# Overlapping column-filter halves with a fold, re-staggered first-phase gate work, and a variance-to-rsqrt path that reads PSUM directly on ScalarE

A Trainium2 kernel in raw Bass, reviewed for correctness before it was run.

## The reference

~~~python
import numpy as np
import jax
import jax.numpy as jnp
def _softmax(x, axis=-1):
    return jax.nn.softmax(x, axis=axis)
def _gelu(x):
    return jax.nn.gelu(x, approximate=True)
def _silu(x):
    return jax.nn.silu(x)
def _sigmoid(x):
    return jax.nn.sigmoid(x)
def _layernorm(x, axis=-1, eps=1e-5):
    m = jnp.mean(x, axis=axis, keepdims=True)
    v = jnp.var(x, axis=axis, keepdims=True)
    return (x - m) / jnp.sqrt(v + eps)
def _scatter_add(tgt, idx, src, axis=0):
    return tgt.at[idx].add(src)
def _segment_sum(src, seg, n):
    return jax.ops.segment_sum(src, seg, n)
kernel_name = 'mk_conv_seq_d1_conv_nchw64_c0af1e'
def setup_inputs(seed: int = 0):
    np.random.seed(seed)
    _w = jnp.asarray
    def _rec_inputs():
        import jax
        import jax.numpy as jnp
        _gk = jax.random.key(seed)
        x = -0.000125 + 0.9999 * jax.random.normal(jax.random.fold_in(_gk, 1), (2, 64, 512, 512), jnp.float32)
        return x
    x = _rec_inputs()
    def _L0_conv_setup():
        import jax, jax.numpy as jnp
        import numpy as np
        from jax import lax
        _REC_LO = np.array([0.23037781330885523, 0.7148465705525415, 0.6308807679295904, -0.02798376941698385, -0.18703481171888114, 0.030841381835986965, 0.032883011666982945, -0.010597401784997278], dtype=np.float32)
        _DEC_LO = _REC_LO[::-1].copy()
        _DEC_HI = (_REC_LO * np.array([-1.0, 1.0] * 4, dtype=np.float32)).copy()
        _FLEN = 8
        _K = 0.1
        _LN_EPS = 1e-05
        def _dwt_last(x):
            pad = [(0, 0)] * (x.ndim - 1) + [(_FLEN - 1, _FLEN - 1)]
            xe = jnp.pad(x, pad, mode='symmetric')[..., 1:]
            L = xe.shape[-1]
            lhs = xe.reshape(-1, 1, L)
            rhs = jnp.stack([jnp.asarray(_DEC_LO[::-1]), jnp.asarray(_DEC_HI[::-1])])[:, None, :]
            y = lax.conv_general_dilated(lhs, rhs, window_strides=(2,), padding='VALID')
            y = y.reshape(x.shape[:-1] + (2, y.shape[-1]))
            return (y[..., 0, :], y[..., 1, :])
        def _dwt_axis(x, axis):
            x = jnp.swapaxes(x, axis, -1)
            a, d = _dwt_last(x)
            return (jnp.swapaxes(a, axis, -1), jnp.swapaxes(d, axis, -1))
        key = jax.random.key(seed)
        k1, k2, k3 = jax.random.split(key, 3)
        B, C, H, W = (2, 64, 512, 512)
        x = jax.random.normal(k1, (B, C, H, W), dtype=jnp.float32)
        conv_w = jax.random.normal(k2, (C, C), dtype=jnp.float32) * (1.0 / np.sqrt(C))
        conv_b = jax.random.normal(k3, (C,), dtype=jnp.float32) * 0.01
        ln_w = jnp.ones((C,), dtype=jnp.float32)
        ln_b = jnp.zeros((C,), dtype=jnp.float32)
        return {'x': x, 'conv_w': conv_w, 'conv_b': conv_b, 'ln_w': ln_w, 'ln_b': ln_b}
    _L0_conv_all = _L0_conv_setup()
    _L0_conv_in = {k: v for k, v in _L0_conv_all.items() if k in ('conv_w', 'conv_b', 'ln_w', 'ln_b', )}
    del _L0_conv_all
    return {
        "x": x,
        "L0_conv_conv_w": _L0_conv_in["conv_w"],
        "L0_conv_conv_b": _L0_conv_in["conv_b"],
        "L0_conv_ln_w": _L0_conv_in["ln_w"],
        "L0_conv_ln_b": _L0_conv_in["ln_b"],
    }
def reference(x, L0_conv_conv_w, L0_conv_conv_b, L0_conv_ln_w, L0_conv_ln_b):
    import jax
    import jax.numpy as jnp
    def _L0_conv_ref(x, conv_w, conv_b, ln_w, ln_b):
        import jax, jax.numpy as jnp
        import numpy as np
        from jax import lax
        _REC_LO = np.array([0.23037781330885523, 0.7148465705525415, 0.6308807679295904, -0.02798376941698385, -0.18703481171888114, 0.030841381835986965, 0.032883011666982945, -0.010597401784997278], dtype=np.float32)
        _DEC_LO = _REC_LO[::-1].copy()
        _DEC_HI = (_REC_LO * np.array([-1.0, 1.0] * 4, dtype=np.float32)).copy()
        _FLEN = 8
        _K = 0.1
        _LN_EPS = 1e-05
        def _dwt_last(x):
            pad = [(0, 0)] * (x.ndim - 1) + [(_FLEN - 1, _FLEN - 1)]
            xe = jnp.pad(x, pad, mode='symmetric')[..., 1:]
            L = xe.shape[-1]
            lhs = xe.reshape(-1, 1, L)
            rhs = jnp.stack([jnp.asarray(_DEC_LO[::-1]), jnp.asarray(_DEC_HI[::-1])])[:, None, :]
            y = lax.conv_general_dilated(lhs, rhs, window_strides=(2,), padding='VALID')
            y = y.reshape(x.shape[:-1] + (2, y.shape[-1]))
            return (y[..., 0, :], y[..., 1, :])
        def _dwt_axis(x, axis):
            x = jnp.swapaxes(x, axis, -1)
            a, d = _dwt_last(x)
            return (jnp.swapaxes(a, axis, -1), jnp.swapaxes(d, axis, -1))
        B, C, H, W = x.shape
        aW, dW = _dwt_last(x)
        _, u_LH = _dwt_axis(aW, -2)
        u_HL, _ = _dwt_axis(dW, -2)
        gm = jnp.sqrt(u_LH ** 2 + u_HL ** 2 + 1e-08)
        g = 1.0 / (1.0 + gm ** 2 / _K ** 2)
        up = lambda t: jax.image.resize(t, (B, C, H, W), method='linear')
        u_k = x + up(g * u_LH) + up(g * u_HL)
        y = jnp.einsum('bchw,oc->bohw', u_k, conv_w) + conv_b[None, :, None, None]
        t = jnp.moveaxis(y, 1, -1)
        mu = jnp.mean(t, axis=-1, keepdims=True)
        var = jnp.mean((t - mu) ** 2, axis=-1, keepdims=True)
        t = (t - mu) / jnp.sqrt(var + _LN_EPS) * ln_w + ln_b
        return jnp.moveaxis(jax.nn.relu(t), -1, 1)
    def _gn(v, G=32, eps=1e-5):
        B_, C_, H_, W_ = v.shape
        g = v.reshape(B_, G, C_ // G, H_, W_)
        m = jnp.mean(g, axis=(2, 3, 4), keepdims=True)
        s = jnp.var(g, axis=(2, 3, 4), keepdims=True)
        return ((g - m) / jnp.sqrt(s + eps)).reshape(v.shape)
    def _ln_c(v, eps=1e-6):
        m = jnp.mean(v, axis=1, keepdims=True)
        s = jnp.var(v, axis=1, keepdims=True)
        return (v - m) / jnp.sqrt(s + eps)
    def _ln_t(v, eps=1e-5):
        m = jnp.mean(v, axis=-1, keepdims=True)
        s = jnp.var(v, axis=-1, keepdims=True)
        return (v - m) / jnp.sqrt(s + eps)
    def _to_tokens(v):
        B_, C_, H_, W_ = v.shape
        return v.reshape(B_, C_, H_ * W_).transpose(0, 2, 1)
    def _from_tokens(t, like):
        B_, C_, H_, W_ = like.shape
        return t.transpose(0, 2, 1).reshape(B_, C_, H_, W_)
    x = _L0_conv_ref(x, L0_conv_conv_w, L0_conv_conv_b, L0_conv_ln_w, L0_conv_ln_b)
    return x
_drawn_inputs = setup_inputs
def setup_inputs(seed=0):
    import zlib
    import numpy as np
    out = dict(_drawn_inputs(seed))
    spreads = {'L0_conv_ln_w': (1.0, 0.2), 'L0_conv_ln_b': (0.0, 0.1)}
    factors = {'L0_conv_conv_b': 5.937}
    for name, (base, spread) in spreads.items():
        noise = np.random.default_rng([zlib.crc32(name.encode()), seed]).standard_normal(out[name].shape)
        drawn = base * np.exp(spread * noise) if base else spread * noise
        out[name] = jnp.asarray(drawn.astype(out[name].dtype))
    for name, factor in factors.items():
        out[name] = (out[name] * factor).astype(out[name].dtype)
    return out
~~~

## The kernel before

This version passed the check below.

~~~python
from contextlib import ExitStack
import concourse.bass as bass
from concourse import mybir
import numpy as np
F32 = mybir.dt.float32
F32R = mybir.dt.float32r
ALU = mybir.AluOpType
ACT = mybir.ActivationFunctionType
AX = mybir.AxisListType
B, C, H, W = 2, 64, 512, 512
P = 128
NIMG = B * C
TAPS = 8
L = (H + TAPS - 1) // 2
NB = H // P
BW = P // 2 + 3
SPLIT = P
K_GATE = 0.1
LN_EPS = 1e-5
GATE_ONE = 1.0 + 1e-8 / K_GATE ** 2
MB = 88
MSTART = [0, MB, L - MB]
MPAD = L + 2
SEG = [(0, 172), (172, 170), (342, 170)]
SEGLOW = [0, 86, L - MB]
ROWS = 8
RG = ROWS // 2
TPS = B * RG
STEPS = H // ROWS
TRIPS = STEPS // 2
VB = 4
STAT = VB // 2 - 1
LAG = TPS + STAT + 2
def filter_bands():
    lo = np.array([0.23037781330885523, 0.7148465705525415, 0.6308807679295904, -0.02798376941698385,
                   -0.18703481171888114, 0.030841381835986965, 0.032883011666982945,
                   -0.010597401784997278], dtype=np.float32)
    hi = (lo * np.array([-1.0, 1.0] * 4, dtype=np.float32))[::-1]
    full = np.zeros((2, L, H), np.float32)
    for f, taps in enumerate((lo, hi)):
        for n in range(L):
            for k in range(TAPS):
                i = 2 * n - (TAPS - 2) + k
                i = -1 - i if i < 0 else 2 * H - 1 - i if i >= H else i
                full[f, n, i] += taps[k]
    bands = np.zeros((P, NB, 2, BW), np.float32)
    for q in range(NB):
        bands[:, q] = full[:, q * BW - 3 * q:q * BW - 3 * q + BW, q * P:(q + 1) * P].transpose(2, 0, 1)
    return bands
def lerp(n):
    s = (n + 0.5) * L / H - 0.5
    i = int(np.floor(s))
    f = s - i
    return i, (0.0 if i < 0 else 1.0 if i + 1 >= L else 1.0 - f), (1.0 if i < 0 else 0.0 if i + 1 >= L else f)
def column_upsampler():
    up = np.zeros((MB, W), np.float32)
    for (w0, n), low in zip(SEG, SEGLOW):
        for w in range(w0, w0 + n):
            i, a, b = lerp(w)
            for k, v in ((i, a), (i + 1, b)):
                if v:
                    up[k - low, w] = v
    return up
def row_weights():
    f = np.zeros((C, 2, H), np.float32)
    for h in range(H):
        _, a, b = lerp(h)
        f[:, 0, h], f[:, 1, h] = -a, -b
    return f.reshape(P, H)
def selectors():
    p = np.arange(P)
    parity = (p[:, None] % 2 == np.arange(2)[None]).astype(np.float32)
    mean = np.zeros((P, TPS // VB, P // VB), np.float32)
    spread = np.zeros((P, TPS, P), np.float32)
    for t in range(TPS):
        mean[p, t // VB, 2 * (t // VB) + p % 2] = 1.0 / C
        spread[P // VB * (t % VB) + 2 * (t // VB) + p % 2, t, p] = 1.0
    return parity, mean, spread
def build(nc, x, conv_wt, conv_b, ln_w, ln_b, c_bands, c_up, c_rows, c_parity, c_mean, c_spread, out):
    m_dram = nc.dram_tensor("m_scratch", (NIMG, MPAD, L), F32, kind="Internal").ap()
    x_img = x.rearrange("b c (q p) w -> (b c) p q w", p=P)
    x_step = x.rearrange("b c (s g r) w -> s b c g (r w)", g=2, r=RG)
    out_step = out.rearrange("b c (s g r) w -> s b c g (r w)", g=2, r=RG)
    with ExitStack() as ctx:
        def sb(name, shape, dt=F32):
            return ctx.enter_context(nc.sbuf_tensor(name, shape, dt))
        def sem(name):
            return ctx.enter_context(nc.semaphore(name))
        bands = sb("bands", [P, NB, 2, BW])
        up_in = sb("up_in", [MB, W])
        up_w = sb("up_w", [MB, W], F32R)
        rows_f = sb("rows_f", [P, H])
        parity = sb("parity", [P, 2])
        mean_sel = sb("mean_sel", [P, TPS // VB, P // VB])
        spread_sel = sb("spread_sel", [P, TPS, P], F32R)
        gate_one = sb("gate_one", [P, 1])
        zero_row = sb("zero_row", [P, L])
        w_t = sb("w_t", [P, C])
        w_cent = sb("w_cent", [P, C])
        w_sum = sb("w_sum", [P, 1])
        w_blk = sb("w_blk", [P, C, 2])
        b_rows = sb("b_rows", [P, C])
        b_sum = sb("b_sum", [P, 1])
        b_col = sb("b_col", [P, 1])
        b_cent = sb("b_cent", [P, 1])
        lnw_col = sb("lnw_col", [P, 1])
        lnb_col = sb("lnb_col", [P, 1])
        hl = sb("hl", [MB, 2, 3, L])
        det = sb("det", [MB, 2, 3, L])
        energy = sb("energy", [MB, 2, 3, L])
        logd = sb("logd", [MB, 3, L])
        rec = sb("rec", [MB, 2, 3, L])
        resid = sb("resid", [MB, 3, L])
        scaled = sb("scaled", [MB, 3, L])
        m_out = sb("m_out", [MB, 2, 3, L])
        x_rows = sb("x_rows", [P, 2, B, RG, W])
        m_rows = sb("m_rows", [P, 2, ROWS, B, L])
        w_rows = sb("w_rows", [P, 2, ROWS, C])
        q_hi = sb("q_hi", [MB, 2, 3, P], F32R)
        q_lo = sb("q_lo", [MB, 2, 3, P], F32R)
        y_sq = sb("y_sq", [P, 2 * VB, W])
        y = sb("y", [P, 2, B, RG, W])
        spread_in = m_rows[:].rearrange("p u r b l -> p (u r b l)")[:, 0:TPS * P].rearrange("p (t m) -> p t m", t=TPS)
        sq = y_sq[:].rearrange("p v w -> p (v w)")[0:MB, 0:2 * 3 * 2 * L].rearrange(
            "p (u k f n) -> p u k f n", u=2, k=3, f=2)
        x_in = y[:].rearrange("p u b r w -> p (u b r w)").rearrange("p (u q w) -> p u q w", u=4, q=NB)[:, 0:2]
        hfilt = x_rows[:].rearrange("p u b r w -> p (u b r w)")[:, 0:4 * NB * L].rearrange(
            "p (u q f n) -> p u q f n", u=2, q=NB, f=2)
        var = sb("var", [P, W])
        lvar = sb("lvar", [P, W])
        r_try = sb("r_try", [P, W])
        vr = sb("vr", [P, W])
        vrr = sb("vrr", [P, W])
        rstd = sb("rstd", [P, W])
        r_hi = sb("r_hi", [P, 2, W], F32R)
        r_lo = sb("r_lo", [P, 2, W], F32R)
        banks = ctx.enter_context(nc.psum_tensor("banks", [P, 8, 512], F32))
        const_in = sem("const_in")
        zero_set = sem("zero_set")
        pads_out = sem("pads_out")
        dve_chain = sem("dve_chain")
        ready = sem("ready")
        x_landed = [sem(f"x_landed{i}") for i in range(2)]
        m_stored = [sem(f"m_stored{i}") for i in range(2)]
        h_done = sem("h_done")
        h_act = sem("h_act")
        h_dve = sem("h_dve")
        w_done = sem("w_done")
        hl_done = sem("hl_done")
        sq_done = sem("sq_done")
        det_done = sem("det_done")
        energy_done = sem("energy_done")
        log_done = sem("log_done")
        rec_done = sem("rec_done")
        resid_done = sem("resid_done")
        scaled_done = sem("scaled_done")
        m_done = sem("m_done")
        xr_landed = [[sem(f"xr_landed{i}{b}") for b in range(B)] for i in range(2)]
        mr_landed = [sem(f"mr_landed{i}") for i in range(2)]
        y_stored = [[sem(f"y_stored{i}{b}") for b in range(B)] for i in range(2)]
        wr_done = sem("wr_done")
        q_done = sem("q_done")
        qhi_done = sem("qhi_done")
        q_copied = sem("q_copied")
        y_done = sem("y_done")
        ysq_done = sem("ysq_done")
        y_copied = sem("y_copied")
        v_done = sem("v_done")
        var_done = sem("var_done")
        lvar_done = sem("lvar_done")
        rtry_done = sem("rtry_done")
        vr_done = sem("vr_done")
        vrr_done = sem("vrr_done")
        rstd_done = sem("rstd_done")
        rhi_done = sem("rhi_done")
        r_done = sem("r_done")
        bc_done = sem("bc_done")
        norm_done = sem("norm_done")
        relu_done = sem("relu_done")
        NCONST = 11
        WREADY = 1
        block = ctx.enter_context(nc.Block())
        def h_bank(col_block):
            return banks[:, 2 * (col_block % 2):2 * (col_block % 2) + 2, :]
        def w_bank(row_block):
            return banks[0:MB, 4 + 2 * (row_block % 2):6 + 2 * (row_block % 2), 0:L]
        def q_bank(t):
            return banks[0:MB, t % 2, 0:3 * P].rearrange("p (s m) -> p s m", s=3)
        def y_bank(t):
            return banks[:, 2 + t % 2, :]
        def v_bank(step):
            return banks[:, 4 + step % 2, :]
        def bc_bank(t):
            return banks[:, 6 + t % 2, :]
        @block.sync
        def _(sp):
            for dst, src in ((bands[:], c_bands), (up_in[:], c_up), (rows_f[:], c_rows), (parity[:], c_parity),
                             (mean_sel[:], c_mean), (spread_in, c_spread)):
                sp.dma_start(dst, src).then_inc(const_in, 16)
            sp.dma_start(w_t[:], bass.AP(conv_wt.tensor, 0, [[C, C], [0, 2], [1, C]])).then_inc(const_in, 16)
            for col, src in ((b_col, conv_b), (lnw_col, ln_w), (lnb_col, ln_b)):
                sp.dma_start(col[:], bass.AP(src.tensor, 0, [[1, C], [0, 2], [1, 1]])).then_inc(const_in, 16)
            sp.dma_start(b_rows[:], bass.AP(conv_b.tensor, 0, [[0, P], [1, C]])).then_inc(const_in, 16)
            sp.wait_ge(zero_set, 1)
            sp.dma_start(m_dram[:, 0, :], zero_row[:]).then_inc(pads_out, 16)
            sp.dma_start(m_dram[:, MPAD - 1, :], zero_row[:]).then_inc(pads_out, 16)
            def load_image(i, u):
                sp.dma_start(x_in[:, u], x_img[i]).then_inc(x_landed[u], 16)
            load_image(0, 0)
            load_image(1, 1)
            with sp.Fori(1, NIMG // 2) as p:
                for u in range(2):
                    sp.wait_ge(h_done, 8 * p + NB * u - NB)
                    load_image(2 * p + u, u)
            def load_step(p, u, first):
                for b in range(B):
                    if not first:
                        sp.wait_ge(y_done, 2 * TPS * p + TPS * u - 2 * TPS + RG * b + RG)
                    sp.dma_start(x_rows[:, u, b].rearrange("p r w -> p (r w)"),
                                 x_step[2 * p + u, b]).then_inc(xr_landed[u][b], 16)
                if not first:
                    sp.wait_ge(q_done, 2 * TPS * p + TPS * u - TPS)
                for r in range(ROWS):
                    h2 = (2 * p + u) * (2 * ROWS) + 2 * r + 1
                    low = (h2 * L + H) // (2 * H)
                    for b in range(B):
                        src = m_dram[b * C:(b + 1) * C, bass.ds(low, 2), :]
                        sp.dma_start(m_rows[:, u, r, b, :], src).then_inc(mr_landed[u], 16)
            sp.wait_ge(pads_out, 32)
            for u in range(2):
                sp.wait_ge(m_stored[u], 3 * 16 * (NIMG // 2))
            for u in range(2):
                load_step(0, u, True)
            with sp.Fori(1, TRIPS) as p:
                for u in range(2):
                    load_step(p, u, False)
        @block.gpsimd
        def _(pool):
            def store_image(i, p, u):
                pool.wait_ge(m_done, 2 * p + u + 1)
                both = m_dram[i, 1:1 + 2 * MB, :].rearrange("(k p) w -> p k w", p=MB)
                pool.dma_start(both, m_out[:, u, 0:2, :]).then_inc(m_stored[u], 16)
                lap = 2 * MB - MSTART[2]
                cut = MB - 80
                pool.dma_start(m_dram[i, 1 + 2 * MB:1 + MSTART[2] + cut, :],
                               m_out[lap:cut, u, 2, :]).then_inc(m_stored[u], 16)
                pool.dma_start(m_dram[i, 1 + MSTART[2] + cut:1 + L, :],
                               m_out[cut:MB, u, 2, :]).then_inc(m_stored[u], 16)
            with pool.Fori(0, NIMG // 2) as p:
                for u in range(2):
                    store_image(2 * p + u, p, u)
            with pool.Fori(0, TRIPS) as p:
                for u in range(2):
                    for b in range(B):
                        pool.wait_ge(relu_done, 2 * TPS * p + TPS * u + RG * b + RG)
                        pool.dma_start(out_step[2 * p + u, b],
                                       y[:, u, b].rearrange("p r w -> p (r w)")).then_inc(y_stored[u][b], 16)
            for u in range(2):
                for b in range(B):
                    pool.wait_ge(y_stored[u][b], 16 * TRIPS)
        @block.tensor
        def _(pe):
            def h_filters(i2, u, first=False):
                pe.wait_ge(x_landed[u], 16 * i2 + 16)
                for q in range(NB):
                    if not (first and q < 2):
                        done = 8 * i2 + NB * u + q - 1
                        pe.wait_ge(h_act, done)
                        pe.wait_ge(h_dve, done)
                    o = h_bank(q)
                    low = o[:, 0, 0:2 * SPLIT].rearrange("p (f n) -> p f n", f=2)
                    high = o[:, 1, 0:2 * (L - SPLIT)].rearrange("p (f n) -> p f n", f=2)
                    def mm(dst, k, rhs, start, stop):
                        return nc.tensor.matmul(dst, x_in[:, u, k, q * P:(q + 1) * P], rhs,
                                                start=start, stop=stop, skip_group_check=True)
                    mm(low[:, :, 0:BW], 0, bands[:, 0], True, False)
                    mm(low[:, :, 64:SPLIT], 1, bands[:, 1, :, 0:64], False, True)
                    mm(high[:, :, 0:3], 1, bands[:, 1, :, 64:BW], True, False)
                    mm(high[:, :, 0:BW], 2, bands[:, 2], False, False)
                    mm(high[:, :, 64:131], 3, bands[:, 3], False, True).then_inc(h_done, 1)
            def w_filters(i2, u, first=False):
                all_copied = 8 * i2 + NB * u + NB
                pe.wait_ge(h_act, all_copied)
                pe.wait_ge(h_dve, all_copied)
                for k in range(3):
                    if not (first and k < 2):
                        done = 6 * i2 + 3 * u + k - 1
                        pe.wait_ge(hl_done, done)
                        pe.wait_ge(det_done, done)
                    o = w_bank(3 * u + k)
                    for f in range(2):
                        for q in range(NB):
                            last = nc.tensor.matmul(o[:, f, 64 * q:64 * q + BW],
                                                    hfilt[:, u, q, 1 - f, MSTART[k]:MSTART[k] + MB],
                                                    bands[:, q, f, :], start=(q == 0), stop=(q == NB - 1),
                                                    skip_group_check=True)
                    last.then_inc(w_done, 1)
            pe.wait_ge(const_in, 16 * NCONST)
            h_filters(0, 0, first=True)
            h_filters(0, 1)
            w_filters(0, 0, first=True)
            h_filters(1, 0)
            w_filters(0, 1)
            with pe.Fori(1, NIMG // 2 - 1) as p:
                h_filters(p, 1)
                w_filters(p, 0)
                h_filters(p + 1, 0)
                w_filters(p, 1)
            h_filters(NIMG // 2 - 1, 1)
            w_filters(NIMG // 2 - 1, 0)
            w_filters(NIMG // 2 - 1, 1)
            def conv_m(p, k):
                p, k = p + k // (2 * TPS), k % (2 * TPS)
                u, t = k // TPS, k % TPS
                b, r = t // RG, t % RG
                if t == 0:
                    pe.wait_ge(mr_landed[u], 16 * ROWS * B * p + 16 * ROWS * B)
                    pe.wait_ge(wr_done, 2 * p + u + 1)
                if not (isinstance(p, int) and p == 0 and k < 2):
                    pe.wait_ge(q_copied, 2 * TPS * p + k - 1)
                o = q_bank(k)
                for s in range(3):
                    cols = o[:, s, :].rearrange("p (c g) -> p g c", g=2)
                    for g in range(2):
                        last = nc.tensor.matmul(cols[:, g, :],
                                                m_rows[:, u, RG * g + r, b, SEGLOW[s]:SEGLOW[s] + MB],
                                                w_rows[:, u, RG * g + r, :], start=True, stop=True)
                last.then_inc(q_done, 1)
            def conv_x(p, k):
                u, t = k // TPS, k % TPS
                b, r = t // RG, t % RG
                if r == 0:
                    pe.wait_ge(xr_landed[u][b], 16 * p + 16)
                if not (isinstance(p, int) and p == 0 and k < 2):
                    pe.wait_ge(y_copied, 2 * TPS * p + k - 1)
                o = y_bank(k)
                nc.tensor.matmul(o, w_blk[:].rearrange("p c g -> p (c g)"), x_rows[:, u, b, r, :],
                                 start=True, stop=False, skip_group_check=True)
                pe.wait_ge(q_copied, 2 * TPS * p + k + 1)
                for s, (w0, n) in enumerate(SEG):
                    for part in (q_hi, q_lo):
                        last = nc.tensor.matmul(o[:, w0:w0 + n], part[:, k % 2, s, :], up_w[:, w0:w0 + n],
                                                start=False, stop=(s == 2 and part is q_lo), skip_group_check=True)
                last.then_inc(y_done, 1)
            def variances(p, k):
                u, v = (k % (2 * TPS)) // TPS, k % TPS // VB
                pe.wait_ge(ysq_done, 2 * TPS * p + k + VB)
                if v == 0 and not (isinstance(p, int) and p == 0):
                    pe.wait_ge(var_done, 2 * p + k // TPS - 1)
                for t in range(VB):
                    rows = slice(P // VB * t, P // VB * (t + 1))
                    last = nc.tensor.matmul(v_bank(u)[rows, :], mean_sel[:, v, :], y_sq[:, (k + t) % (2 * VB), :],
                                            start=(v == 0), stop=(v == TPS // VB - 1))
                last.then_inc(v_done, 1)
            def spread(p, k, first=False):
                u, t = (k % (2 * TPS)) // TPS, k % TPS
                if t == 0:
                    pe.wait_ge(r_done, 2 * p + k // TPS + 1)
                if not (first and k < 2):
                    pe.wait_ge(norm_done, 2 * TPS * p + k - 1)
                nc.tensor.matmul(bc_bank(k), spread_sel[:, t, :], r_hi[:, u, :], start=True, stop=False)
                nc.tensor.matmul(bc_bank(k), spread_sel[:, t, :], r_lo[:, u, :],
                                 start=False, stop=True).then_inc(bc_done, 1)
            def trip(p, first=False, last=False):
                for k in range(2 * TPS):
                    if not (last and k == 2 * TPS - 1):
                        conv_m(p, k + 1)
                    if not (first and k < LAG):
                        spread(p, k - LAG, first)
                    if k % VB == STAT and not (first and k < VB):
                        variances(p, k - STAT - VB)
                    conv_x(p, k)
            pe.wait_ge(ready, WREADY)
            for bank_user in (h_act, h_dve):
                pe.wait_ge(bank_user, NB * NIMG)
            for bank_user in (hl_done, det_done):
                pe.wait_ge(bank_user, 3 * NIMG)
            conv_m(0, 0)
            trip(0, first=True)
            with pe.Fori(1, TRIPS - 1) as p:
                trip(p)
            trip(TRIPS - 1, last=True)
            variances(TRIPS, -VB)
            for k in range(-LAG, 0):
                spread(TRIPS, k)
        @block.scalar
        def _(act):
            nc.scalar.preload_act_table_set("natural_log_exp_and_others")
            act.wait_ge(ready, WREADY)
            def copy_h(i2, u, q):
                act.wait_ge(h_done, 8 * i2 + NB * u + q + 1)
                if q == 0 and not (isinstance(i2, int) and i2 == 0):
                    act.wait_ge(w_done, 6 * i2 + 3 * u - 3)
                nc.scalar.copy(hfilt[:, u, q, :, 0:SPLIT],
                               h_bank(q)[:, 0, 0:2 * SPLIT].rearrange("p (f n) -> p f n", f=2)).then_inc(h_act, 1)
            def squares(i2, u):
                for k in range(3):
                    act.wait_ge(w_done, 6 * i2 + 3 * u + k + 1)
                    if k == 0 and not (isinstance(i2, int) and i2 == 0):
                        act.wait_ge(energy_done, 2 * i2 + u - 1)
                    o = w_bank(3 * u + k)
                    nc.scalar.activation(sq[:, u, k], o, ACT.Square, scale=1.0 / K_GATE).then_inc(sq_done, 1)
                    nc.scalar.copy(hl[:, u, k, :], o[:, 1, :]).then_inc(hl_done, 1)
            def log(i2, u):
                act.wait_ge(energy_done, 2 * i2 + u + 1)
                if not (isinstance(i2, int) and i2 == 0 and u == 0):
                    act.wait_ge(rec_done, 2 * i2 + u)
                nc.scalar.activation(logd[:], energy[:, u], ACT.Ln, bias=gate_one[0:MB, :]).then_inc(log_done, 1)
            def exp(i2, u):
                act.wait_ge(log_done, 2 * i2 + u + 1)
                if not (isinstance(i2, int) and i2 == 0):
                    act.wait_ge(m_done, 2 * i2 + u - 1)
                nc.scalar.activation(rec[:, u], logd[:], ACT.Exp, scale=-1.0).then_inc(rec_done, 1)
            def step(i2, u, before=True, after=True):
                n2, nu = i2 + u, 1 - u
                b2, bu = i2 - 1 + u, 1 - u
                for q in range(NB):
                    if after:
                        copy_h(n2, nu, q)
                    if before and q == 0:
                        log(b2, bu)
                    if before and q == 1:
                        exp(b2, bu)
                squares(i2, u)
            for q in range(NB):
                copy_h(0, 0, q)
            step(0, 0, before=False)
            step(0, 1)
            with act.Fori(1, NIMG // 2 - 1) as p:
                step(p, 0)
                step(p, 1)
            step(NIMG // 2 - 1, 0)
            step(NIMG // 2 - 1, 1, after=False)
            log(NIMG // 2 - 1, 1)
            exp(NIMG // 2 - 1, 1)
            def copy_q(p, k):
                act.wait_ge(q_done, 2 * TPS * p + k + 1)
                if not (isinstance(p, int) and p == 0 and k < 2):
                    act.wait_ge(y_done, 2 * TPS * p + k - 1)
                nc.scalar.copy(q_hi[:, k % 2], q_bank(k)).then_inc(qhi_done, 1)
            def square_y(p, k):
                u, b, r = k // TPS, k % TPS // RG, k % RG
                act.wait_ge(y_copied, 2 * TPS * p + k + 1)
                if k % VB == 0 and not (isinstance(p, int) and p == 0 and k < 2 * VB):
                    act.wait_ge(v_done, 2 * TPS // VB * p + k // VB - 1)
                nc.scalar.activation(y_sq[:, k % (2 * VB), :], y[:, u, b, r, :], ACT.Square).then_inc(ysq_done, 1)
            def first_rsqrt(n, first):
                act.wait_ge(var_done, n + 1)
                if not first:
                    act.wait_ge(rstd_done, n)
                nc.scalar.activation(lvar[:], var[:], ACT.Ln).then_inc(lvar_done, 1)
                act.wait_ge(lvar_done, n + 1)
                nc.scalar.activation(r_try[:], lvar[:], ACT.Exp, scale=-0.5).then_inc(rtry_done, 1)
            def relu(p, k):
                k %= 2 * TPS
                u, b, r = k // TPS, k % TPS // RG, k % RG
                act.wait_ge(norm_done, relu_at(p, k))
                nc.scalar.activation(y[:, u, b, r, :], y[:, u, b, r, :], ACT.Relu, scale=lnw_col[:],
                                     bias=lnb_col[:]).then_inc(relu_done, 1)
            def relu_at(p, k):
                return 2 * TPS * p + k + 1
            def trip(p, first=False, last=False):
                for k in range(2 * TPS):
                    if not (last and k == 2 * TPS - 1):
                        copy_q(p, k + 1)
                    if k % TPS == STAT and not (first and k < TPS):
                        first_rsqrt(2 * p + k // TPS - 1, first and k < 2 * TPS)
                    square_y(p, k)
                    if k >= LAG:
                        relu(p, k - LAG)
                    elif not first:
                        relu(p - 1, k - LAG + 2 * TPS)
            copy_q(0, 0)
            trip(0, first=True)
            with act.Fori(1, TRIPS - 1) as p:
                trip(p)
            trip(TRIPS - 1, last=True)
            first_rsqrt(STEPS - 1, False)
            for k in range(2 * TPS - LAG, 2 * TPS):
                relu(TRIPS - 1, k)
        @block.vector
        def _(dve):
            nc.vector.memset(zero_row[:], 0.0).then_inc(zero_set, 1)
            nc.vector.memset(gate_one[:], GATE_ONE)
            dve.wait_ge(const_in, 16 * NCONST)
            nc.vector.tensor_copy(spread_sel[:], spread_in)
            nc.vector.tensor_copy(up_w[:], up_in[:])
            nc.vector.reduce_sum(w_sum[:], w_t[:], AX.X)
            nc.vector.reduce_sum(b_sum[:], b_rows[:], AX.X).then_inc(dve_chain, 1)
            dve.wait_ge(dve_chain, 1)
            nc.vector.tensor_scalar(w_sum[:], w_sum[:], -1.0 / C, None, ALU.mult)
            nc.vector.tensor_scalar(b_sum[:], b_sum[:], -1.0 / C, None, ALU.mult).then_inc(dve_chain, 1)
            dve.wait_ge(dve_chain, 2)
            nc.vector.tensor_scalar(w_cent[:], w_t[:], w_sum[:], None, ALU.add)
            nc.vector.tensor_scalar(b_cent[:], b_col[:], b_sum[:], None, ALU.add).then_inc(dve_chain, 1)
            dve.wait_ge(dve_chain, 3)
            nc.vector.tensor_tensor(w_blk[:], w_cent[:].unsqueeze(2).to_broadcast([P, C, 2]),
                                    parity[:].unsqueeze(1).to_broadcast([P, C, 2]), ALU.mult).then_inc(ready, 1)
            def copy_h(i2, u, q):
                dve.wait_ge(h_done, 8 * i2 + NB * u + q + 1)
                if q == 0 and not (isinstance(i2, int) and i2 == 0):
                    dve.wait_ge(w_done, 6 * i2 + 3 * u - 3)
                nc.vector.tensor_copy(hfilt[:, u, q, :, SPLIT:L],
                                      h_bank(q)[:, 1, 0:2 * (L - SPLIT)].rearrange("p (f n) -> p f n", f=2)
                                      ).then_inc(h_dve, 1)
            def details(i2, u):
                for k in range(3):
                    dve.wait_ge(hl_done, 6 * i2 + 3 * u + k + 1)
                    if k == 0 and not (isinstance(i2, int) and i2 == 0):
                        dve.wait_ge(scaled_done, 2 * i2 + u - 1)
                    nc.vector.tensor_tensor(det[:, u, k, :], w_bank(3 * u + k)[:, 0, :], hl[:, u, k, :],
                                            ALU.add).then_inc(det_done, 1)
                dve.wait_ge(sq_done, 6 * i2 + 3 * u + 3)
                if not (isinstance(i2, int) and i2 == 0):
                    dve.wait_ge(resid_done, 2 * i2 + u - 1)
                nc.vector.tensor_tensor(energy[:, u], sq[:, u, :, 0, :], sq[:, u, :, 1, :],
                                        ALU.add).then_inc(energy_done, 1)
            def gate(i2, u, part):
                n = 2 * i2 + u + 1
                if part == 0:
                    dve.wait_ge(rec_done, n)
                    nc.vector.scalar_tensor_tensor(resid[:], energy[:, u], GATE_ONE, rec[:, u],
                                                   ALU.add, ALU.mult).then_inc(resid_done, 1)
                if part == 1:
                    dve.wait_ge(resid_done, n)
                    dve.wait_ge(det_done, 3 * n)
                    nc.vector.scalar_tensor_tensor(scaled[:], resid[:], -2.0, det[:, u],
                                                   ALU.add, ALU.mult).then_inc(scaled_done, 1)
                if part == 2:
                    dve.wait_ge(scaled_done, n)
                    if not (isinstance(i2, int) and i2 == 0):
                        dve.wait_ge(m_stored[u], 3 * 16 * i2)
                    nc.vector.tensor_tensor(m_out[:, u], scaled[:], rec[:, u], ALU.mult).then_inc(m_done, 1)
            def step(i2, u, before=True, after=True):
                for q in range(NB):
                    if after:
                        copy_h(i2 + u, 1 - u, q)
                    if before and q >= 1:
                        gate(i2 - 1 + u, 1 - u, q - 1)
                details(i2, u)
            for q in range(NB):
                copy_h(0, 0, q)
            step(0, 0, before=False)
            step(0, 1)
            with dve.Fori(1, NIMG // 2 - 1) as p:
                step(p, 0)
                step(p, 1)
            step(NIMG // 2 - 1, 0)
            step(NIMG // 2 - 1, 1, after=False)
            for part in range(3):
                gate(NIMG // 2 - 1, 1, part)
            def row_weights_of(p, u, first=False):
                if not first:
                    dve.wait_ge(q_done, 2 * TPS * p + TPS * u - TPS)
                f = rows_f[:, bass.ds((2 * p + u) * ROWS, ROWS)]
                nc.vector.tensor_tensor(w_rows[:, u], f.unsqueeze(2).to_broadcast([P, ROWS, C]),
                                        w_cent[:].unsqueeze(1).to_broadcast([P, ROWS, C]),
                                        ALU.mult).then_inc(wr_done, 1)
            def copy_y(p, k):
                u, b, r = k // TPS, k % TPS // RG, k % RG
                dve.wait_ge(y_done, 2 * TPS * p + k + 1)
                if r == 0 and not (isinstance(p, int) and p == 0):
                    dve.wait_ge(y_stored[u][b], 16 * p)
                nc.vector.tensor_scalar(y[:, u, b, r, :], y_bank(k), b_cent[:], None, ALU.add).then_inc(y_copied, 1)
            def split_q(p, k):
                dve.wait_ge(qhi_done, 2 * TPS * p + k + 1)
                if not (isinstance(p, int) and p == 0 and k < 2):
                    dve.wait_ge(y_done, 2 * TPS * p + k - 1)
                nc.vector.tensor_tensor(q_lo[:, k % 2], q_bank(k), q_hi[:, k % 2].bitcast(F32),
                                        ALU.subtract).then_inc(q_copied, 1)
            def read_variance(n, u, first):
                dve.wait_ge(v_done, TPS // VB * n + TPS // VB)
                if not first:
                    dve.wait_ge(vr_done, n)
                nc.vector.tensor_scalar(var[:], v_bank(u), LN_EPS, None, ALU.add).then_inc(var_done, 1)
            def finish_rsqrt(n, p2, u):
                dve.wait_ge(rtry_done, n + 1)
                nc.vector.tensor_tensor(vr[:], var[:], r_try[:], ALU.mult).then_inc(vr_done, 1)
                dve.wait_ge(vr_done, n + 1)
                nc.vector.scalar_tensor_tensor(vrr[:], vr[:], -0.5, r_try[:], ALU.mult, ALU.mult).then_inc(vrr_done, 1)
                dve.wait_ge(vrr_done, n + 1)
                nc.vector.scalar_tensor_tensor(rstd[:], vrr[:], 1.5, r_try[:], ALU.add, ALU.mult).then_inc(rstd_done, 1)
                dve.wait_ge(rstd_done, n + 1)
                if p2 is not None:
                    dve.wait_ge(bc_done, p2)
                nc.vector.tensor_copy(r_hi[:, u, :], rstd[:]).then_inc(rhi_done, 1)
                dve.wait_ge(rhi_done, n + 1)
                nc.vector.tensor_tensor(r_lo[:, u, :], rstd[:], r_hi[:, u, :].bitcast(F32),
                                        ALU.subtract).then_inc(r_done, 1)
            def normalise(p, k):
                u, b, r = k // TPS, k % TPS // RG, k % RG
                dve.wait_ge(bc_done, 2 * TPS * p + k + 1)
                nc.vector.tensor_tensor(y[:, u, b, r, :], bc_bank(k), y[:, u, b, r, :], ALU.mult).then_inc(norm_done, 1)
            def trip(p, first=False, last=False):
                for k in range(2 * TPS):
                    u = k // TPS
                    stats = k % TPS == STAT and not (first and k < TPS)
                    if not (last and k == 2 * TPS - 1):
                        split_q(p, k + 1)
                    if stats:
                        read_variance(2 * p + u - 1, 1 - u, first and u == 1)
                    copy_y(p, k)
                    if k >= LAG:
                        normalise(p, k - LAG)
                    elif not first:
                        normalise(p - 1, k - LAG + 2 * TPS)
                    if stats:
                        free = None if first else 2 * TPS * p + TPS * u - 2 * TPS
                        finish_rsqrt(2 * p + u - 1, free, 1 - u)
                    if k % TPS == STAT + 1 and not (last and u == 1):
                        row_weights_of(p + u, 1 - u, first and u == 0)
            row_weights_of(0, 0, first=True)
            split_q(0, 0)
            trip(0, first=True)
            with dve.Fori(1, TRIPS - 1) as p:
                trip(p)
            trip(TRIPS - 1, last=True)
            read_variance(STEPS - 1, 1, False)
            finish_rsqrt(STEPS - 1, 2 * TPS * TRIPS - 2 * TPS, 1)
            for k in range(2 * TPS - LAG, 2 * TPS):
                normalise(TRIPS - 1, k)
_INS = ['x', 'L0_conv_conv_w', 'L0_conv_conv_b', 'L0_conv_ln_w', 'L0_conv_ln_b']
_OUTS = [((B, C, H, W), 'float32')]
def kernel(**inputs):
    import numpy as _np
    import concourse.bacc as _bacc
    from concourse import mybir as _mybir
    from concourse.bass_utils import run_bass_kernel_spmd as _run
    nc = _bacc.Bacc("TRN2", target_bir_lowering=False, num_devices=1)
    arrays, args = {}, []
    given = [(name, inputs[name]) for name in _INS]
    given[1] = ("conv_w_transposed", _np.asarray(given[1][1]).T)
    parity, mean, spread = selectors()
    given += [("bands", filter_bands()), ("up", column_upsampler()), ("rows", row_weights()),
              ("parity", parity), ("mean", mean), ("spread", spread)]
    for name, a in given:
        a = _np.ascontiguousarray(a)
        arrays[f"in_{name}_dram"] = a
        args.append(nc.dram_tensor(f"in_{name}_dram", a.shape, _mybir.dt.from_np(a.dtype), kind="ExternalInput").ap())
    for i, (shape, dtype) in enumerate(_OUTS):
        dt = _mybir.dt.from_np(_np.dtype(dtype))
        args.append(nc.dram_tensor(f"out_{i}_dram", shape, dt, kind="ExternalOutput").ap())
    build(nc, *args)
    r = _run(nc, [arrays], core_ids=[0])
    got = tuple(r.results[0][f"out_{i}_dram"] for i in range(len(_OUTS)))
    return got[0]
~~~

## The change

The column filter now writes two equal 131-wide halves in two PSUM banks, so each image block needs four uniform matmuls. The three outputs shared by the halves are summed afterwards by one small VectorE add, and the image store skips the unused partial rows. Energies and gate steps are spread over the VectorE loop so that ScalarE and TensorE wait less. In the second phase ScalarE takes the logarithm straight from the variance bank with an epsilon bias, and TensorE issues the variance matmuls earlier, which shortens the chain to the reciprocal square root.

~~~diff
--- before.py
+++ after.py
@@ -13,14 +13,15 @@
 TAPS = 8
 L = (H + TAPS - 1) // 2
 NB = H // P
 BW = P // 2 + 3
-SPLIT = P
+HALF = P + 3
+LAP = 2 * HALF - L
 K_GATE = 0.1
 LN_EPS = 1e-5
 GATE_ONE = 1.0 + 1e-8 / K_GATE ** 2
 MB = 88
-MSTART = [0, MB, L - MB]
+MSTART = [0, MB, 2 * HALF - MB]
 MPAD = L + 2
 SEG = [(0, 172), (172, 170), (342, 170)]
 SEGLOW = [0, 86, L - MB]
 ROWS = 8
@@ -93,8 +94,9 @@
         parity = sb("parity", [P, 2])
         mean_sel = sb("mean_sel", [P, TPS // VB, P // VB])
         spread_sel = sb("spread_sel", [P, TPS, P], F32R)
         gate_one = sb("gate_one", [P, 1])
+        ln_eps = sb("ln_eps", [P, 1])
         zero_row = sb("zero_row", [P, L])
         w_t = sb("w_t", [P, C])
         w_cent = sb("w_cent", [P, C])
         w_sum = sb("w_sum", [P, 1])
@@ -123,9 +125,9 @@
         spread_in = m_rows[:].rearrange("p u r b l -> p (u r b l)")[:, 0:TPS * P].rearrange("p (t m) -> p t m", t=TPS)
         sq = y_sq[:].rearrange("p v w -> p (v w)")[0:MB, 0:2 * 3 * 2 * L].rearrange(
             "p (u k f n) -> p u k f n", u=2, k=3, f=2)
         x_in = y[:].rearrange("p u b r w -> p (u b r w)").rearrange("p (u q w) -> p u q w", u=4, q=NB)[:, 0:2]
-        hfilt = x_rows[:].rearrange("p u b r w -> p (u b r w)")[:, 0:4 * NB * L].rearrange(
+        hfilt = x_rows[:].rearrange("p u b r w -> p (u b r w)")[:, 0:4 * NB * 2 * HALF].rearrange(
             "p (u q f n) -> p u q f n", u=2, q=NB, f=2)
         var = sb("var", [P, W])
         lvar = sb("lvar", [P, W])
         r_try = sb("r_try", [P, W])
@@ -144,8 +146,9 @@
         m_stored = [sem(f"m_stored{i}") for i in range(2)]
         h_done = sem("h_done")
         h_act = sem("h_act")
         h_dve = sem("h_dve")
+        folded = sem("folded")
         w_done = sem("w_done")
         hl_done = sem("hl_done")
         sq_done = sem("sq_done")
         det_done = sem("det_done")
@@ -180,9 +183,10 @@
         NCONST = 11
         WREADY = 1
         block = ctx.enter_context(nc.Block())
         def h_bank(col_block):
-            return banks[:, 2 * (col_block % 2):2 * (col_block % 2) + 2, :]
+            pair = banks[:, 2 * (col_block % 2):2 * (col_block % 2) + 2, 0:2 * HALF]
+            return pair.rearrange("p h (f n) -> p h f n", f=2)
         def w_bank(row_block):
             return banks[0:MB, 4 + 2 * (row_block % 2):6 + 2 * (row_block % 2), 0:L]
         def q_bank(t):
             return banks[0:MB, t % 2, 0:3 * P].rearrange("p (s m) -> p s m", s=3)
@@ -227,9 +231,9 @@
                         src = m_dram[b * C:(b + 1) * C, bass.ds(low, 2), :]
                         sp.dma_start(m_rows[:, u, r, b, :], src).then_inc(mr_landed[u], 16)
             sp.wait_ge(pads_out, 32)
             for u in range(2):
-                sp.wait_ge(m_stored[u], 3 * 16 * (NIMG // 2))
+                sp.wait_ge(m_stored[u], 4 * 16 * (NIMG // 2))
             for u in range(2):
                 load_step(0, u, True)
             with sp.Fori(1, TRIPS) as p:
                 for u in range(2):
@@ -237,16 +241,12 @@
         @block.gpsimd
         def _(pool):
             def store_image(i, p, u):
                 pool.wait_ge(m_done, 2 * p + u + 1)
-                both = m_dram[i, 1:1 + 2 * MB, :].rearrange("(k p) w -> p k w", p=MB)
-                pool.dma_start(both, m_out[:, u, 0:2, :]).then_inc(m_stored[u], 16)
-                lap = 2 * MB - MSTART[2]
-                cut = MB - 80
-                pool.dma_start(m_dram[i, 1 + 2 * MB:1 + MSTART[2] + cut, :],
-                               m_out[lap:cut, u, 2, :]).then_inc(m_stored[u], 16)
-                pool.dma_start(m_dram[i, 1 + MSTART[2] + cut:1 + L, :],
-                               m_out[cut:MB, u, 2, :]).then_inc(m_stored[u], 16)
+                for k, at, rows, n in ((0, 0, MB, 0), (1, 0, P - MB, MB),
+                                       (1, HALF - MB, L - MB - P, P), (2, 0, MB, L - MB)):
+                    pool.dma_start(m_dram[i, 1 + n:1 + n + rows, :],
+                                   m_out[at:at + rows, u, k, :]).then_inc(m_stored[u], 16)
             with pool.Fori(0, NIMG // 2) as p:
                 for u in range(2):
                     store_image(2 * p + u, p, u)
             with pool.Fori(0, TRIPS) as p:
@@ -267,22 +267,16 @@
                         done = 8 * i2 + NB * u + q - 1
                         pe.wait_ge(h_act, done)
                         pe.wait_ge(h_dve, done)
                     o = h_bank(q)
-                    low = o[:, 0, 0:2 * SPLIT].rearrange("p (f n) -> p f n", f=2)
-                    high = o[:, 1, 0:2 * (L - SPLIT)].rearrange("p (f n) -> p f n", f=2)
-                    def mm(dst, k, rhs, start, stop):
-                        return nc.tensor.matmul(dst, x_in[:, u, k, q * P:(q + 1) * P], rhs,
-                                                start=start, stop=stop, skip_group_check=True)
-                    mm(low[:, :, 0:BW], 0, bands[:, 0], True, False)
-                    mm(low[:, :, 64:SPLIT], 1, bands[:, 1, :, 0:64], False, True)
-                    mm(high[:, :, 0:3], 1, bands[:, 1, :, 64:BW], True, False)
-                    mm(high[:, :, 0:BW], 2, bands[:, 2], False, False)
-                    mm(high[:, :, 64:131], 3, bands[:, 3], False, True).then_inc(h_done, 1)
+                    for k in range(NB):
+                        n = 64 * (k % 2)
+                        last = nc.tensor.matmul(o[:, k // 2, :, n:n + BW], x_in[:, u, k, q * P:(q + 1) * P],
+                                                bands[:, k], start=(k % 2 == 0), stop=(k % 2 == 1),
+                                                skip_group_check=True)
+                    last.then_inc(h_done, 1)
             def w_filters(i2, u, first=False):
-                all_copied = 8 * i2 + NB * u + NB
-                pe.wait_ge(h_act, all_copied)
-                pe.wait_ge(h_dve, all_copied)
+                pe.wait_ge(folded, 2 * i2 + u + 1)
                 for k in range(3):
                     if not (first and k < 2):
                         done = 6 * i2 + 3 * u + k - 1
                         pe.wait_ge(hl_done, done)
@@ -362,14 +356,14 @@
                 nc.tensor.matmul(bc_bank(k), spread_sel[:, t, :], r_lo[:, u, :],
                                  start=False, stop=True).then_inc(bc_done, 1)
             def trip(p, first=False, last=False):
                 for k in range(2 * TPS):
+                    if k % VB == STAT and not (first and k < VB):
+                        variances(p, k - STAT - VB)
                     if not (last and k == 2 * TPS - 1):
                         conv_m(p, k + 1)
                     if not (first and k < LAG):
                         spread(p, k - LAG, first)
-                    if k % VB == STAT and not (first and k < VB):
-                        variances(p, k - STAT - VB)
                     conv_x(p, k)
             pe.wait_ge(ready, WREADY)
             for bank_user in (h_act, h_dve):
                 pe.wait_ge(bank_user, NB * NIMG)
@@ -390,10 +384,9 @@
             def copy_h(i2, u, q):
                 act.wait_ge(h_done, 8 * i2 + NB * u + q + 1)
                 if q == 0 and not (isinstance(i2, int) and i2 == 0):
                     act.wait_ge(w_done, 6 * i2 + 3 * u - 3)
-                nc.scalar.copy(hfilt[:, u, q, :, 0:SPLIT],
-                               h_bank(q)[:, 0, 0:2 * SPLIT].rearrange("p (f n) -> p f n", f=2)).then_inc(h_act, 1)
+                nc.scalar.copy(hfilt[:, u, q, :, 0:HALF], h_bank(q)[:, 0]).then_inc(h_act, 1)
             def squares(i2, u):
                 for k in range(3):
                     act.wait_ge(w_done, 6 * i2 + 3 * u + k + 1)
                     if k == 0 and not (isinstance(i2, int) and i2 == 0):
@@ -416,11 +409,10 @@
                 b2, bu = i2 - 1 + u, 1 - u
                 for q in range(NB):
                     if after:
                         copy_h(n2, nu, q)
-                    if before and q == 0:
+                    if before and q == 1:
                         log(b2, bu)
-                    if before and q == 1:
                         exp(b2, bu)
                 squares(i2, u)
             for q in range(NB):
                 copy_h(0, 0, q)
@@ -443,13 +435,13 @@
                 act.wait_ge(y_copied, 2 * TPS * p + k + 1)
                 if k % VB == 0 and not (isinstance(p, int) and p == 0 and k < 2 * VB):
                     act.wait_ge(v_done, 2 * TPS // VB * p + k // VB - 1)
                 nc.scalar.activation(y_sq[:, k % (2 * VB), :], y[:, u, b, r, :], ACT.Square).then_inc(ysq_done, 1)
-            def first_rsqrt(n, first):
-                act.wait_ge(var_done, n + 1)
+            def first_rsqrt(n, u, first):
+                act.wait_ge(v_done, TPS // VB * n + TPS // VB)
                 if not first:
                     act.wait_ge(rstd_done, n)
-                nc.scalar.activation(lvar[:], var[:], ACT.Ln).then_inc(lvar_done, 1)
+                nc.scalar.activation(lvar[:], v_bank(u), ACT.Ln, bias=ln_eps[:]).then_inc(lvar_done, 1)
                 act.wait_ge(lvar_done, n + 1)
                 nc.scalar.activation(r_try[:], lvar[:], ACT.Exp, scale=-0.5).then_inc(rtry_done, 1)
             def relu(p, k):
                 k %= 2 * TPS
@@ -463,9 +455,9 @@
                 for k in range(2 * TPS):
                     if not (last and k == 2 * TPS - 1):
                         copy_q(p, k + 1)
                     if k % TPS == STAT and not (first and k < TPS):
-                        first_rsqrt(2 * p + k // TPS - 1, first and k < 2 * TPS)
+                        first_rsqrt(2 * p + k // TPS - 1, 1 - k // TPS, first)
                     square_y(p, k)
                     if k >= LAG:
                         relu(p, k - LAG)
                     elif not first:
@@ -474,15 +466,16 @@
             trip(0, first=True)
             with act.Fori(1, TRIPS - 1) as p:
                 trip(p)
             trip(TRIPS - 1, last=True)
-            first_rsqrt(STEPS - 1, False)
+            first_rsqrt(STEPS - 1, 1, False)
             for k in range(2 * TPS - LAG, 2 * TPS):
                 relu(TRIPS - 1, k)
         @block.vector
         def _(dve):
             nc.vector.memset(zero_row[:], 0.0).then_inc(zero_set, 1)
             nc.vector.memset(gate_one[:], GATE_ONE)
+            nc.vector.memset(ln_eps[:], LN_EPS)
             dve.wait_ge(const_in, 16 * NCONST)
             nc.vector.tensor_copy(spread_sel[:], spread_in)
             nc.vector.tensor_copy(up_w[:], up_in[:])
             nc.vector.reduce_sum(w_sum[:], w_t[:], AX.X)
@@ -499,18 +492,21 @@
             def copy_h(i2, u, q):
                 dve.wait_ge(h_done, 8 * i2 + NB * u + q + 1)
                 if q == 0 and not (isinstance(i2, int) and i2 == 0):
                     dve.wait_ge(w_done, 6 * i2 + 3 * u - 3)
-                nc.vector.tensor_copy(hfilt[:, u, q, :, SPLIT:L],
-                                      h_bank(q)[:, 1, 0:2 * (L - SPLIT)].rearrange("p (f n) -> p f n", f=2)
-                                      ).then_inc(h_dve, 1)
-            def details(i2, u):
-                for k in range(3):
-                    dve.wait_ge(hl_done, 6 * i2 + 3 * u + k + 1)
-                    if k == 0 and not (isinstance(i2, int) and i2 == 0):
-                        dve.wait_ge(scaled_done, 2 * i2 + u - 1)
-                    nc.vector.tensor_tensor(det[:, u, k, :], w_bank(3 * u + k)[:, 0, :], hl[:, u, k, :],
-                                            ALU.add).then_inc(det_done, 1)
+                nc.vector.tensor_copy(hfilt[:, u, q, :, HALF:2 * HALF], h_bank(q)[:, 1]).then_inc(h_dve, 1)
+            def fold(i2, u):
+                dve.wait_ge(h_act, 8 * i2 + NB * u + NB)
+                dve.wait_ge(h_dve, 8 * i2 + NB * u + NB)
+                both = hfilt[:, u, :, :, HALF:HALF + LAP]
+                nc.vector.tensor_tensor(both, both, hfilt[:, u, :, :, HALF - LAP:HALF], ALU.add).then_inc(folded, 1)
+            def detail(i2, u, k):
+                dve.wait_ge(hl_done, 6 * i2 + 3 * u + k + 1)
+                if k == 0 and not (isinstance(i2, int) and i2 == 0):
+                    dve.wait_ge(scaled_done, 2 * i2 + u - 1)
+                nc.vector.tensor_tensor(det[:, u, k, :], w_bank(3 * u + k)[:, 0, :], hl[:, u, k, :],
+                                        ALU.add).then_inc(det_done, 1)
+            def energies(i2, u):
                 dve.wait_ge(sq_done, 6 * i2 + 3 * u + 3)
                 if not (isinstance(i2, int) and i2 == 0):
                     dve.wait_ge(resid_done, 2 * i2 + u - 1)
                 nc.vector.tensor_tensor(energy[:, u], sq[:, u, :, 0, :], sq[:, u, :, 1, :],
@@ -528,26 +524,36 @@
                                                    ALU.add, ALU.mult).then_inc(scaled_done, 1)
                 if part == 2:
                     dve.wait_ge(scaled_done, n)
                     if not (isinstance(i2, int) and i2 == 0):
-                        dve.wait_ge(m_stored[u], 3 * 16 * i2)
+                        dve.wait_ge(m_stored[u], 4 * 16 * i2)
                     nc.vector.tensor_tensor(m_out[:, u], scaled[:], rec[:, u], ALU.mult).then_inc(m_done, 1)
             def step(i2, u, before=True, after=True):
+                n2, b2, v = i2 + u, i2 - 1 + u, 1 - u
                 for q in range(NB):
                     if after:
-                        copy_h(i2 + u, 1 - u, q)
-                    if before and q >= 1:
-                        gate(i2 - 1 + u, 1 - u, q - 1)
-                details(i2, u)
+                        copy_h(n2, v, q)
+                    if before and q == 0:
+                        energies(b2, v)
+                    if before and q == 2:
+                        gate(b2, v, 0)
+                if after:
+                    fold(n2, v)
+                for k in range(3):
+                    if before and k < 2:
+                        gate(b2, v, k + 1)
+                    detail(i2, u, k)
             for q in range(NB):
                 copy_h(0, 0, q)
+            fold(0, 0)
             step(0, 0, before=False)
             step(0, 1)
             with dve.Fori(1, NIMG // 2 - 1) as p:
                 step(p, 0)
                 step(p, 1)
             step(NIMG // 2 - 1, 0)
             step(NIMG // 2 - 1, 1, after=False)
+            energies(NIMG // 2 - 1, 1)
             for part in range(3):
                 gate(NIMG // 2 - 1, 1, part)
             def row_weights_of(p, u, first=False):
                 if not first:
@@ -568,9 +574,9 @@
                     dve.wait_ge(y_done, 2 * TPS * p + k - 1)
                 nc.vector.tensor_tensor(q_lo[:, k % 2], q_bank(k), q_hi[:, k % 2].bitcast(F32),
                                         ALU.subtract).then_inc(q_copied, 1)
             def read_variance(n, u, first):
-                dve.wait_ge(v_done, TPS // VB * n + TPS // VB)
+                dve.wait_ge(lvar_done, n + 1)
                 if not first:
                     dve.wait_ge(vr_done, n)
                 nc.vector.tensor_scalar(var[:], v_bank(u), LN_EPS, None, ALU.add).then_inc(var_done, 1)
             def finish_rsqrt(n, p2, u):
~~~

## The check

The check is the build for the chip, then a run in the instruction-level simulator with its race detector on. The run must end, and the outputs must be finite and agree with the reference within bounds. The ways it can end:

A. it passes
B. a data race: two accesses to the same memory (SBUF, PSUM or DRAM) that nothing orders, a PSUM bank conflict among them
C. a semaphore race: a wait that different increments can meet, or an increment or clear that is not ordered with a wait and can change what the wait sees
D. deadlock or hang: instructions wait on each other for ever, whether the build finds the cycle, the simulator stops, or the run times out
E. NaN or inf turns up in an output or on the way
F. wrong values: finite, but they differ from the reference by more than the check allows
G. a read of memory that was never written or still holds another tile's data, or an access out of bounds
H. the build refuses the kernel: no space, an operand or instruction that the hardware rules do not allow, or a check of the builder such as low-precision accumulation
I. the chip stops the program with an error

## The review, before the run

**Geometry (safe).** HALF=131, LAP=3, L=259. Half 0 holds outputs 0..130 and half 1 holds 128..258. Outputs 128..130 are partial in both halves. `fold` adds columns 128..130 into 131..133. MSTART is [0, 88, 174], so row block 1 has garbage only in local rows 40..42.
- The stores write rows 0..87, 88..127, 128..170 (local 43..85) and 171..258. There is no gap and no overlap, and the garbage rows are finite and never stored.
- The `hfilt` view needs 16·262=4192 of 8192 elements.
- Each h bank gets one `start=True`. The second matmul adds on columns 64..66 and overwrites where the bits are clear.

**Fold (safe).** `fold` waits for `h_act` and `h_dve` at 4(n+1). PE waits `folded` ≥ n+1, and folds run in image order 0..127. The next overwrite of `hfilt[:, u]` waits `w_done` 3(n-1), which comes after the fold.

**Stores (safe).** There are four DMAs of 16 each. The waits became `4 * 16 * i2` and 4096 in total. No later store can be issued before the wait on that buffer is met.

**First-phase order (safe).** `energies(n-1)` runs in VectorE step n after the first copy.
- Its `sq_done` 3n comes from ScalarE step n-1. ScalarE's `log` needs `energy_done` n before the third copy. `gate` part 0 needs `rec_done` n after VectorE's third copy. No cycle appears.
- `det` is protected by `scaled_done`, `rec` by `m_done`, `energy` by `resid_done`, and `hl` through PE's `det_done` wait.

**Variance banks (safe).** ScalarE reads `v_bank(u)` after `v_done` 2n+2. VectorE reads it after `lvar_done` n+1. PE restarts that bank only after `var_done`. No two engines share the bank unordered, and the u arguments match the parity of n. Moving `variances` forward needs squares only up to index k-2, which belong to earlier iterations, so it does not deadlock. `ln_eps` is covered by `ready`, as `gate_one` is.

**Least trusted: `var` between `read_variance` and `finish_rsqrt`.** Both accesses are on VectorE:
- `nc.vector.tensor_scalar(var[:], v_bank(u), LN_EPS, ...).then_inc(var_done, 1)`
- `dve.wait_ge(rtry_done, n + 1)` followed by `nc.vector.tensor_tensor(vr[:], var[:], r_try[:], ALU.mult)`

Before the change, ScalarE's `first_rsqrt` waited `var_done` n+1, so `rtry_done` implied that `var` was complete. Now `first_rsqrt` waits `v_done` and reads PSUM. Its Ln comes before the `var` write, because `read_variance` itself waits `lvar_done`. Exp waits only `lvar_done`. After `lvar_done`, VectorE's `var` write and ScalarE's Exp run in parallel, so `rtry_done` says nothing about `var`.

The waits between the two do not close the gap:
- For k%8==1, `copy_y(k)` waits `y_done`, and its PE chain has seen only `split_q(k)` and `copy_y(k-2)`. Both were issued before `read_variance`.
- `normalise(k-11)` waits `bc_done`, which depends on older normalisations and an older `r_done`.
- The only wait on `var_done` is PE's, before a later bank reuse.
- At the tail, `read_variance(STEPS - 1, 1, False)` is followed directly by `finish_rsqrt`, with no VectorE instruction between them.

Program order is not enough. The Trainium skill's "VectorE: DVE Perf Modes" page says that the drain does not make a same-engine read after write safe without a semaphore. It also says that one intervening operation hid the effect on hardware, and the tail has none. Every other VectorE read after write here is ordered by a semaphore, among them `vr_done`, `vrr_done`, `rstd_done`, `rhi_done`, `resid_done`, `det_done`, `h_dve`. The missing line is `dve.wait_ge(var_done, n + 1)`. A detector that demands semaphore order should report it at the first step's rsqrt, in trip 0 at k=9.

**Numerics.** Ln(v+eps) is the same value as before, and the Newton step is unchanged.

Chances: A 0.20, B 0.71, C 0.02, D 0.02, E 0.005, F 0.02, G 0.01, H 0.01, I 0.005.

Forecast: B

## The result

The version failed with a data race.

~~~text
RaceCondition: Single-core race (core 0)
READ(var) without proper synchronization with prior op WRITE(var) which is DVE instruction #1571, but this READ is only synchronized with DVE instructions through #1569.
Prior Instruction I-3049 : DVE TensorScalarPtr wait:S[lvar_done]>=1 out=[dt.float32@var_set:[[512, 128], [1, 512]]] in=[dt.float32@banks_set+2048:[[4096, 128], [1, 512]], 0.00001] op0=AluOpType.add reverse0=False op1=AluOpType.bypass reverse1=False apply_transpose=False is_tensor_scalar_addr=False is_scalar_tensor_tensor=False is_tensor_tensor_scan=False negate_second_output=False  update:S[var_done]++1
Current Instruction I-3053 : DVE TensorTensor wait:S[rtry_done]>=1 out=[dt.float32@vr_set:[[512, 128], [1, 512]]] in=[dt.float32@var_set:[[512, 128], [1, 512]], dt.float32@r_try_set:[[512, 128], [1, 512]]] op=AluOpType.mult  update:S[vr_done]++1
~~~

## The repair

A later version passed the same check. Against the failing version:

~~~diff
--- before.py
+++ after.py
@@ -581,6 +581,7 @@
                 nc.vector.tensor_scalar(var[:], v_bank(u), LN_EPS, None, ALU.add).then_inc(var_done, 1)
             def finish_rsqrt(n, p2, u):
                 dve.wait_ge(rtry_done, n + 1)
+                dve.wait_ge(var_done, n + 1)
                 nc.vector.tensor_tensor(vr[:], var[:], r_try[:], ALU.mult).then_inc(vr_done, 1)
                 dve.wait_ge(vr_done, n + 1)
                 nc.vector.scalar_tensor_tensor(vrr[:], vr[:], -0.5, r_try[:], ALU.mult, ALU.mult).then_inc(vrr_done, 1)
~~~

## Why

**The fault.** The change moved ScalarE's logarithm from the SBUF tile `var` to the PSUM bank. It thereby removed the only semaphore ordering between VectorE's write of `var` and VectorE's read of it.

Before the change, `first_rsqrt` began with `act.wait_ge(var_done, n + 1)`. VectorE's `dve.wait_ge(rtry_done, n + 1)` therefore also implied that `var` had been written. The order was `var` write, Ln, Exp, multiply.

After the change, `first_rsqrt` waits on `v_done` and reads `v_bank(u)`. `read_variance` waits `dve.wait_ge(lvar_done, n + 1)`, so the `var` write follows Ln. Exp also waits only on `lvar_done`. The `var` write and Exp can thus run side by side after Ln, and `rtry_done` reports on Exp alone. `finish_rsqrt` then reads `var[:]` after `rtry_done` only.

**How the message comes about.** The failing pair has `lvar_done>=1` and `rtry_done>=1`, so n = 0. The input at `banks_set+2048` is bank 4, which is `v_bank(0)`. With TPS = 8 and STAT = 1, that is trip 0 of the second phase, k = 9.

The numbers can be counted, leaving out waits:
- The prelude has 12 VectorE instructions. The first phase has 12 per image over 128 images. Together they make 1548.
- `row_weights_of(0, 0)` is #1549 and `split_q(0, 0)` is #1550.
- k = 0 to 7 take two each, plus one `row_weights_of` at k = 2, which reaches #1567.
- k = 8 gives `split_q` #1568 and `copy_y` #1569.
- k = 9 gives `split_q` #1570 and `read_variance` #1571.

So #1569 is `copy_y(0, 8)`. ScalarE learned of it when `square_y(0, 8)` waited for `y_copied` ≥ 9. ScalarE's later Exp passes that knowledge on through `rtry_done`.

The other wait between the write and the read is on `y_done` ≥ 10 in `copy_y(0, 9)`. PE's `conv_x(0, 9)` had waited for `q_copied` ≥ 10, which is #1568, and for `y_copied` ≥ 8. That is older still. Nothing reaches #1571, which is what the tool prints.

**The repair.** The single added line, `dve.wait_ge(var_done, n + 1)` in `finish_rsqrt`, removes the fault. `var_done` rises once per `read_variance`, so n + 1 is reached only when the write for step n has completed. The increment stands earlier in the same engine's program, so the wait cannot deadlock. The line sits in the shared helper, so it covers every step, including the tail call after the last trip.

It is a cure, because it waits for the write's own completion. The reverse hazard was already covered by `dve.wait_ge(vr_done, n)` in `read_variance`.

The 131-wide halves, `fold`, the four stores, the new gate order and the earlier `variances` are untouched by the repair, and they passed with it.

**Not settled.** The failing run stopped at its first race, so it says nothing of its output values. No run shows whether a stale `var` was ever actually read.

## On a chip

It could do harm: the Trainium skill's "VectorE: DVE Perf Modes" page reports that a same-engine read after write with no semaphore returned stale data on trn2 in forms such as a `[P,1]` result used as the next operation's scalar operand and a copy of the tail of a tile just written, and that one intervening VectorE operation removed the effect. The full-tile elementwise read here is not one of the measured forms. Inside the loop `copy_y` stands between the write and the read, but at the tail `read_variance(STEPS - 1, 1, False)` is followed directly by `finish_rsqrt`, so the last step is the most exposed. No chip run of this kernel is shown.

## The review in hindsight

The review was right and named the pair, the step and the missing wait. The deciding step was asking what `rtry_done` still implied once `first_rsqrt` no longer waited on `var_done`: "so `rtry_done` says nothing about `var`". It then checked the remaining waits, `y_done` and `bc_done`, and found that each reached only older VectorE work.

Its prediction of "trip 0 at k=9" matches the reported semaphore values and the instruction count. The repair is the line it proposed.

One small imprecision: for k = 9 in trip 0 there is no `normalise` at all, since LAG is 11 and the trip is the first. The `bc_done` argument applies only from later steps on. It did not affect the conclusion.

## What to carry to other kernels

When a consumer on another engine is switched to a different source, list every later wait that relied on its old wait indirectly. Here a semaphore from ScalarE had also been vouching for a VectorE write, and it stopped doing so without its name or count changing. Program order on one engine does not replace a semaphore for a read after write: the race detector rejects it, and the Trainium skill's "VectorE: DVE Perf Modes" page reports stale reads on trn2. The fix here was to wait on the write's own semaphore, at the count for that step, just before the read.
